# A change to a kernel

A Trainium2 kernel in raw Bass. Each change is traced through the code before it is run; then its result is given, and at the end why.

## The inputs

From the reference program:

~~~python
kernel_name = 'mk_seq_preln_d1_jaxref_r8_592c4d'
~~~

The reference program's inputs, by name, type and shape:

~~~text
L0_attn_x: float32 [4, 512, 256]
L0_attn_Wq: float32 [256, 128]
L0_attn_Wk: float32 [256, 128]
L0_attn_Wkg1: float32 [256, 16]
L0_attn_Wkg2: float32 [16, 128]
L0_attn_bkg2: float32 [128]
L0_attn_Wv: float32 [256, 256]
L0_attn_Wg: float32 [256, 256]
L0_attn_bg: float32 [256]
L0_attn_Wo: float32 [256, 256]
L0_attn_ln1_w: float32 [256]
L0_attn_ln2_w: float32 [256]
L0_attn_W1: float32 [256, 704]
L0_attn_W3: float32 [256, 704]
L0_attn_W2: float32 [704, 256]
L0_ffn_gate_w: float32 [256, 8]
L0_ffn_gate_b: float32 [8]
L0_ffn_fc1_w: float32 [8, 256, 1024]
L0_ffn_fc1_b: float32 [8, 1024]
L0_ffn_fc2_w: float32 [8, 1024, 256]
L0_ffn_fc2_b: float32 [8, 256]
L0_ffn_alpha: float32 [8]
~~~

## The kernel

This version passes the check below. Parts that the changes do not touch are left out, as marked.

~~~python
from contextlib import ExitStack
import concourse.bass as bass
from concourse import mybir
F32 = mybir.dt.float32
F32R = mybir.dt.float32r
BF16 = mybir.dt.bfloat16
I32 = mybir.dt.int32
U32 = mybir.dt.uint32
ALU = mybir.AluOpType
ACT = mybir.ActivationFunctionType
AX = mybir.AxisListType
P = 128
LN_EXP = "natural_log_exp_and_others"
def build(nc, x, Wq, Wk, Wkg1, Wkg2, bkg2, Wv, Wg, bg, Wo, ln1_w, ln2_w, W1, W3, W2,
          gate_w, gate_b, fc1_w, fc1_b, fc2_w, fc2_b, alpha, out):
    B, L, D = x.shape
    HK = Wq.shape[1]
    H = 16
    KD = HK // H
    HD = D // H
    MLP = W1.shape[1]
    E, _, F = fc1_w.shape
    T = B * L
    TT = L // P
    KB = D // P
    MB = -(-MLP // P)
    MLAST = MLP - (MB - 1) * P
    FB = F // P
    DB = P // H
# ... lines 30 to 34 left out
    PAIR = 2
    TILE = PAIR * P
    NV = E * FB + 2 * KB + 1
    COLS = T // P + 4 * PAIR
# ... lines 39 to 47 left out
    with ExitStack() as ctx:
# ... lines 49 to 53 left out
        def sem(name):
            return ctx.enter_context(nc.semaphore(name))
        ring = [psum("ring0", [P, L]), psum("ring1", [P, L])]
        mix_ps = psum("mix_ps", [P, TT, D])
        up_ps = [psum("up0_ps", [P, L]), psum("up1_ps", [P, L])]
# ... lines 59 to 71 left out
        def s1(name, shape, dt=F32):
            return sb(name, shape, dt, one)
        xin = s1("xin", [P, TT, D])
# ... lines 75 to 104 left out
        y_keep = s1("y_keep", [P, TT, D])
        x_keep = s1("x_keep", [P, TT, D])
        x1x = s1("x1x", [P, TT, D])
        gate_sb = s1("gate_sb", [P, KB, E])
        gb_bc = s1("gb_bc", [P, E])
        al_bc = s1("al_bc", [P, E])
        earlier = s1("earlier", [P, P], BF16)
        ones_bf = s1("ones_bf", [P, P], BF16)
# ... lines 113 to 122 stand in the diff
        logit = s1("logit", [P, TT, E])
        top = s1("top", [P, TT, 8])
        topi = s1("topi", [P, TT, 8], U32)
        topf = s1("topf", [P, TT, 2])
        chosen = s1("chosen", [P, 2, TT, E])
        picked = s1("picked", [P, 2, TT, E])
        mask = s1("mask", [P, TT, E], BF16)
# ... lines 130 to 139 stand in the diff
        over = s1("over", [P, E, T // TILE])
# ... lines 141 to 153 left out
        o_sb = s1("o_sb", [P, TT, H, HD])
        o_sq = s1("o_sq", [P, TT, H, HD])
        ogT = [s1(f"ogT{i}", [P, KB, L], F32R) for i in range(2)]
        x1 = s1("x1", [P, TT, D])
# ... lines 158 to 200 left out
        w_mlp = sem("w_mlp")
# ... lines 202 to 207 left out
        y_ready = sem("y_ready")
# ... lines 209 to 227 left out
        v_lo = sem("v_lo")
# ... lines 229 to 235 stand in the diff
        qs_ready = sem("qs_ready")
        qs_used = sem("qs_used")
        o_copied = sem("o_copied")
# ... lines 239 to 247 left out
        x1_ready = sem("x1_ready")
        x1x_ready = sem("x1x_ready")
        x1_squares = sem("x1_squares")
# ... lines 251 to 265 left out
        ln2_stat = sem("ln2_stat")
# ... lines 267 to 271 left out
        x3T_ps = sem("x3T_ps")
# ... lines 273 to 278 stand in the diff
        slot_ps = sem("slot_ps")
        record_ready = sem("record_ready")
# ... lines 281 to 318 left out
        def late(eng, s, v):
            if not (isinstance(v, int) and v <= 0):
                settled(eng, s, v)
        def settled(eng, s, v):
            eng.wait_ge(s, v)
            if not isinstance(v, int):
                eng.sem_inc(passed[eng.engine], 1)
# ... lines 326 to 332 left out
        def _(sp):
# ... lines 334 to 354 left out
            sp.dma_start(raw_2[0:MLAST, MB - 1, :], W2[(MB - 1) * P:MLP, :]).then_inc(ld_w2, 16)
            sp.dma_start(b2_bc[:], fc2_b.partition_broadcast(P)).then_inc(ld_small, 16)
            sp.wait_ge(pads_set, 4)
            sp.dma_start(table_view, fill[:]).then_inc(filled, 16)
            def store(b):
                settled(sp, x2_ready, 2 * (b + 1))
# ... lines 361 to 374 stand in the diff
                if e == 0:
                    sp.wait_ge(qs_used, HD * B)
                else:
                    sp.wait_ge(ew1_split, e)
                sp.dma_start(raw_e1[:], fc1_w[e].rearrange("(k p) n -> p k n", p=P)).then_inc(ld_e1, 16)
# ... lines 380 to 386 left out
        def _(pool):
# ... lines 388 to 395 left out
            nc.gpsimd.affine_select(out=ident[:], in_=ident[:], compare_op=ALU.not_equal, fill=1.0, base=0,
                                    pattern=[[-1, P]], channel_multiplier=1).then_inc(const_ready, 1)
            nc.gpsimd.affine_select(out=spread_f[:].rearrange("p j (h k) -> p j h k", k=KD),
                                    in_=spread_f[:].rearrange("p j (h k) -> p j h k", k=KD),
                                    compare_op=ALU.is_equal, fill=0.0, base=0,
                                    pattern=[[-H, DB], [-1, H], [0, KD]], channel_multiplier=1).then_inc(const_ready, 1)
            nc.gpsimd.affine_select(out=gather_k[:], in_=gather_k[:], compare_op=ALU.is_ge, fill=0.0, base=0,
                                    pattern=[[-KD, H]], channel_multiplier=1).then_inc(const_ready, 1)
            pool.wait_ge(const_ready, 3)
            nc.gpsimd.affine_select(out=gather_k[:], in_=gather_k[:], compare_op=ALU.is_ge, fill=0.0, base=KD - 1,
                                    pattern=[[KD, H]], channel_multiplier=-1).then_inc(const_ready, 1)
            nc.gpsimd.affine_select(out=earlier[:], in_=earlier[:], compare_op=ALU.is_gt, fill=0.0, base=0,
                                    pattern=[[1, P]], channel_multiplier=-1).then_inc(const_ready, 1)
            nc.gpsimd.iota(eight[:], pattern=[[1, E]], base=0, channel_multiplier=0,
# ... lines 410 to 428 stand in the diff
                    settled(pool, q_ready, b + 1)
                late(pool, qs_used, HD * b + d - 1)
                nc.gpsimd.tensor_tensor(qs[d % 2][:], state[d % 2][:], q_sb[:], ALU.mult).then_inc(qs_ready, 1)
            def write_records(b):
                settled(pool, record_ready, b + 1)
                pool.wait_ge(filled, 16)
                for k in range(2):
                    for t in range(TT):
                        nc.gpsimd.indirect_dma_start(
                            out=table_dram, out_offset=bass.IndirectOffsetOnAxis(ap=where[:, k, t:t + 1], axis=0),
# ... lines 439 to 457 stand in the diff
                    settled(pool, xt_ready, i)
                nc.gpsimd.tensor_copy(row_in[:], table[:, bass.ds(PAIR * i, PAIR), 0]).then_inc(row_in_ready, 1)
                settled(pool, row_in_ready, i + 1)
# ... lines 461 to 497 left out
            settled(pool, gathered, 16 * PAIR * (last + 4))
            settled(pool, added, 16 * PAIR * (last + 1))
        @block.tensor
        def _(pe):
# ... lines 502 to 514 stand in the diff
                for kb in range(KB):
# ... lines 516 to 526 left out
                for kb in range(KB):
# ... lines 528 to 533 stand in the diff
                        if isinstance(b, int) and b == 0:
# ... lines 535 to 552 left out
            def spread_v(b, d):
                if d < 2:
                    pe.wait_ge(g_ready, 2 * b + d + 1)
                else:
                    pe.wait_ge(kv_ready, HD * b + d - 1)
                if d == 0 and isinstance(b, int) and b == 0:
                    pe.wait_ge(spread_ready, 1)
                m, j = divmod(d, DB)
                nc.tensor.matmul(ring[d % 2][:], spread[:, j, :], vT[0][:, m, :], start=True, stop=False)
                nc.tensor.matmul(ring[d % 2][:], spread[:, j, :], vT[1][:, m, :],
                                 start=False, stop=True).then_inc(vrep_ps, 1)
            def sum_keys(b, d):
# ... lines 565 to 584 stand in the diff
                    for kb in range(KB):
                        last = product(res_ps[:, t, :], [z[:, kb, t * P:(t + 1) * P] for z in ogT],
                                       [w[:, kb, :] for w in wo], kb == 0, kb == KB - 1)
                    last.then_inc(wo_ps, 1)
            def mlp_in(b):
                pe.wait_ge(zn2_ready, TT * (b + 1))
                for kb in range(KB):
                    for t in range(TT):
                        last = nc.tensor.transpose(up_ps[kb][:, t * P:(t + 1) * P], zn2[:, t, kb * P:(kb + 1) * P], ident[:])
                    last.then_inc(zn2T_ps, 1)
                pe.wait_ge(zn2T_lo, KB * (b + 1))
# ... lines 596 to 609 left out
            def mlp_down(b, f):
                pe.wait_ge(hT_lo, MB * b + f + 1)
                if f == 0:
                    pe.wait_ge(x1_ready, 2 * (b + 1))
                K = P if f < MB - 1 else MLAST
                for t in range(TT):
                    last = product(res_ps[:, t, :], [z[0:K, t * P:(t + 1) * P] for z in hT[f % 2]],
# ... lines 617 to 649 stand in the diff
                    if d % 2 == 0:
                        mlp_up(b, f)
                    else:
                        mlp_gate(b, f)
                        if f >= 1:
# ... lines 655 to 677 stand in the diff
            def turn(i, first=False):
# ... lines 679 to 721 left out
        def _(act):
# ... lines 723 to 725 left out
            def attn_norm(b):
                act.wait_ge(ln_var, TT * (b + 1))
                nc.scalar.activation(small[:, 0, :], mv[:, :, 1], ACT.Ln, bias=eps[:, 0:1]).then_inc(ln_rstd, 1)
                act.wait_ge(ln_rstd, 3 * b + 1)
                nc.scalar.activation(small[:, 1, :], small[:, 0, :], ACT.Exp, scale=-1.0).then_inc(ln_rstd, 1)
                nc.scalar.activation(small[:, 2, :], small[:, 0, :], ACT.Exp, scale=-0.5).then_inc(ln_rstd, 1)
                act.wait_ge(ln_ms, b + 1)
# ... lines 733 to 743 stand in the diff
                late(act, qs_ready, HD * b)
                nc.scalar.copy(q_sb[:], ring[1][:]).then_inc(q_ready, 1)
                act.wait_ge(z_ps, b + 1)
                late(act, lsig_ready, b)
                nc.scalar.activation(soft[:], ring[0][:], ACT.Abs, bias=cols[:, BK_C:BK_C + 1]).then_inc(z_abs, 1)
                act.wait_ge(z_abs, b + 1)
                nc.scalar.activation(soft[:], soft[:], ACT.Exp, scale=-1.0).then_inc(z_exp, 1)
# ... lines 751 to 753 left out
                late(act, kv_ready, HD * b)
                nc.scalar.mul(k_sb[:], ring[1][:], SCALE).then_inc(k_ready, 1)
# ... lines 756 to 761 stand in the diff
            def head_norm(b):
                act.wait_ge(gn_var, b + 1)
                nc.scalar.activation(o_sum[:, 2], o_sum[:, 1], ACT.Ln, scale=1.0 / HD, bias=eps[:, 0:1]).then_inc(gn_ln, 1)
                act.wait_ge(gn_ln, b + 1)
                nc.scalar.activation(o_sum[:, 3], o_sum[:, 2], ACT.Exp, scale=-0.5).then_inc(gn_rstd, 1)
            def out_proj(b):
                for kb in range(KB):
                    act.wait_ge(ogT_ps, KB * b + kb + 1)
# ... lines 770 to 778 stand in the diff
                for kb in range(KB):
                    act.wait_ge(zn2T_ps, KB * b + kb + 1)
                    nc.scalar.activation(ogT[0][:, kb, :], up_ps[kb][:], ACT.Copy,
                                         scale=cols[:, LN2_C + kb:LN2_C + kb + 1]).then_inc(zn2T_hi, 1)
            def silu_gate(b):
                act.wait_ge(g_ready, 2 * (b + 1))
                late(act, og_ready, b)
                nc.scalar.activation(silu_g[:], g_sb[:], ACT.Silu).then_inc(silu_ready, 1)
            def mlp(b, f):
                act.wait_ge(h1_ps, MB * b + f + 1)
                if f > 0:
                    act.wait_ge(prod_ready, MB * b + f)
                nc.scalar.activation(act1[:], up_ps[0][:], ACT.Silu).then_inc(act1_ready, 1)
                act.wait_ge(prod_ready, MB * b + f + 1)
# ... lines 793 to 811 stand in the diff
                if i == 1:
                    act.wait_ge(pads_set, 2)
                nc.scalar.copy(w[0][:], raw[:]).then_inc(w_mlp_hi, 1)
# ... lines 815 to 837 stand in the diff
            def gelu(i, e, first=False):
# ... lines 839 to 865 left out
        def _(dve):
# ... lines 867 to 872 left out
            def attn_norm(b):
                dve.wait_ge(ld_x, 16 * (b + 1))
                for t in range(TT):
                    V.bn_stats(stats[:, t, :], xin[:, t, :]).then_inc(ln_stat, 1)
                for t in range(TT):
                    settled(dve, ln_stat, TT * b + t + 1)
                    V.bn_aggr(mv[:, t, :], stats[:, t, :]).then_inc(ln_var, 1)
# ... lines 880 to 886 stand in the diff
                dve.wait_ge(ln_rms, 2 * b + 2)
                late(dve, znT_ps, KB * b)
                for t in range(TT):
                    dve.wait_ge(y_ready, TT * b + t + 1)
                    V.tensor_scalar(zn[:, t, :], y[:, t, :], small[:, 5, t:t + 1], None, ALU.mult).then_inc(zn_ready, 1)
            def attn_split(b):
                for kb in range(KB):
# ... lines 894 to 906 stand in the diff
            def attn_gate(b):
                late(dve, silu_ready, b)
                for m in range(2):
                    dve.wait_ge(g_ps, 2 * b + m + 1)
                    V.tensor_tensor(g_sb[:, 2 * m:2 * m + 2, :], ring[m][:].rearrange("p (t d) -> p t d", d=D),
                                    bg_bc[:].unsqueeze(1).broadcast_to([P, 2, D]), ALU.add).then_inc(g_ready, 1)
            def scan(b, d):
                n = HD * b + d
                dve.wait_ge(vrep_ps, n + 1)
                if d == 0:
                    dve.wait_ge(k_ready, b + 1)
                    dve.wait_ge(decay_ready, b + 1)
                late(dve, state_ready, n - 1)
                V.tensor_tensor(kv[d % 2][:], ring[d % 2][:], k_sb[:], ALU.mult).then_inc(kv_ready, 1)
# ... lines 921 to 945 stand in the diff
                dve.wait_ge(gn_chain, 4 * b + 4)
                V.tensor_tensor(o3, o3, over_d(sm[:, 3]), ALU.mult).then_inc(og_ready, 1)
            def out_proj(b):
                for kb in range(KB):
# ... lines 950 to 960 stand in the diff
                dve.wait_ge(x1_ready, 2 * (b + 1))
                for t in range(TT):
                    V.tensor_scalar(zn2[:, t, :], x1[:, t, :], rms[:, 1, t:t + 1], None, ALU.mult).then_inc(zn2_ready, 1)
                for kb in range(KB):
                    dve.wait_ge(zn2T_hi, KB * b + kb + 1)
                    V.scalar_tensor_tensor(ogT[1][:, kb, :], up_ps[kb][:], cols[:, LN2_C + kb:LN2_C + kb + 1],
                                           ogT[0][:, kb, :].bitcast(F32), ALU.mult, ALU.subtract).then_inc(zn2T_lo, 1)
            def mlp(b, f):
                dve.wait_ge(act1_ready, MB * b + f + 1)
                dve.wait_ge(h3_ps, MB * b + f + 1)
                late(dve, hT_lo, MB * b + f)
                V.tensor_tensor(prod[:], up_ps[1][:], act1[:], ALU.mult).then_inc(prod_ready, 1)
                dve.wait_ge(hT_hi, MB * b + f + 1)
                V.tensor_tensor(hT[f % 2][1][:], prod[:], hT[f % 2][0][:].bitcast(F32), ALU.subtract).then_inc(hT_lo, 1)
            def residual(b):
                dve.wait_ge(hT_used, MB * (b + 1))
                dve.wait_ge(x1x_ready, b + 1)
                late(dve, x2_stored, 16 * b)
# ... lines 979 to 1047 stand in the diff
            dve.wait_ge(ld_qk, 48)
            V.tensor_copy(wqk[0][:], raw_qk[:]).then_inc(split_raw, 1)
            kg1_in = raw_kg1[:].unsqueeze(2).broadcast_to([P, KB, P // LOWRANK, LOWRANK])
# ... lines 1051 to 1062 left out
            V.tensor_copy(wg[0][:], raw_g[:]).then_inc(split_raw, 1)
            dve.wait_ge(split_raw, 4)
# ... lines 1065 to 1071 stand in the diff
                scan(0, d)
                if d in (3, 6, 9):
# ... lines 1074 to 1103 stand in the diff
            V.tensor_tensor(over[:], up_ps[1][:, 0:E].unsqueeze(2).broadcast_to([P, E, T // TILE]),
                            tile_steps[:].unsqueeze(1).broadcast_to([P, E, T // TILE]), ALU.is_gt).then_inc(bounds_chain, 1)
            dve.wait_ge(bounds_chain, 2)
            V.tensor_reduce(tiles_f[:], over[:], AX.X, ALU.add).then_inc(bounds_chain, 1)
            dve.wait_ge(bounds_chain, 3)
            V.tensor_scalar(tiles_f[:], tiles_f[:], float(MIN_TILES), None, ALU.max).then_inc(bounds_chain, 1)
# ... lines 1110 to 1198 left out
~~~

## The check

Each version is built for the chip and then run in the instruction-level simulator with its race detector on. The run must end, and the outputs must be finite and agree with the reference within bounds. A version can fail by a data race, a semaphore race, a deadlock, NaN or inf, wrong values, a read of memory that it has not written, or a refusal by the build. The simulator fills memory that was never written with NaN and refuses most reads of bytes that still belong to an earlier tile. The race detector takes semaphore waits and drains, with what follows from them, as order. Queue order serves between TensorE's matmuls and transposes, except in the row-tile case below; on another engine it does not order a compute instruction's write after an earlier compute instruction's read, whatever the distance. It also counts as data races, when nothing orders them, two engines on one PSUM bank and 32-partition quadrant, reads included; two matmuls from different row tiles of one tiling mode into one bank and quadrant; and two Pool instructions in which different Q7 cores both read or both write the same 16 partitions, the cores being counted from each operand's start partition. A wait on an engine's compute instruction covers its earlier compute instructions. Most reads of SBUF or PSUM bytes last written under another tensor's name are refused, padding included.

## Change 1, to the kernel above

~~~diff
--- before.py
+++ after.py
@@ -113,10 +113,9 @@
         eight = s1("eight", [P, E])
         token_id = s1("token_id", [P, T // P], I32)
         tile_steps = s1("tile_steps", [P, T // TILE])
-        first_slot = s1("first_slot", [P, E])
+        first_number = s1("first_number", [P, E])
         o_sum = s1("o_sum", [P, 4, TT, H])
         rms = s1("rms", [P, 2, TT])
-        x1_sq = s1("x1_sq", [P, D])
         stats2 = s1("stats2", [P, TT, 6])
         mv2 = s1("mv2", [P, TT, 2])
         small2 = s1("small2", [P, 2, TT])
@@ -130,10 +129,11 @@
         taken = s1("taken", [P, E])
         taken_t = s1("taken_t", [P, E])
         taken_bf = s1("taken_bf", [P, E], BF16)
-        score = s1("score", [P, 6, TT])
-        pos = s1("pos", [P, 3, 2, TT])
+        scores = s1("scores", [P, 6, TT])
+        number = s1("number", [P, TT, E])
+        numbered = s1("numbered", [P, 2, TT, E])
+        pos = s1("pos", [P, 2, TT])
         pos_i = s1("pos_i", [P, 3, 2, TT], I32)
-        pos_f = s1("pos_f", [P, 2, 2, TT])
         where = s1("where", [P, 2, TT], I32)
         record = s1("record", [P, 2, TT, 4], I32)
         fill = s1("fill", [P, E * COLS, 4], I32)
@@ -229,7 +229,8 @@
         g_ps = sem("g_ps")
         g_ready = sem("g_ready")
         silu_ready = sem("silu_ready")
-        kept = sem("kept")
+        kept_y = sem("kept_y")
+        kept_x = sem("kept_x")
         vrep_ps = sem("vrep_ps")
         kv_ready = sem("kv_ready")
         state_ready = sem("state_ready")
@@ -273,6 +274,8 @@
         x3T_ready = sem("x3T_ready")
         gate_ps = sem("gate_ps")
         route_chain = sem("route_chain")
+        logits_read = sem("logits_read")
+        number_read = sem("number_read")
         score_diff = sem("score_diff")
         score_exp = sem("score_exp")
         mask_ready = sem("mask_ready")
@@ -361,14 +364,26 @@
                 sp.dma_start(out_tiles[:, bass.ds(TT * b, TT), :], x2[:]).then_inc(x2_stored, 16)
                 settled(sp, x3_ready, TT * (b + 1))
                 sp.dma_start(normed_tiles[:, bass.ds(TT * b, TT), :], x3[:]).then_inc(x3_stored, 16)
+            def keep(b):
+                settled(sp, y_ready, TT * (b + 1))
+                late(sp, x1_ready, 2 * b)
+                sp.dma_start(y_keep[:], y[:]).then_inc(kept_y, 16)
+                late(sp, x1x_ready, b)
+                sp.dma_start(x_keep[:], xin[:]).then_inc(kept_x, 16)
             def load(b):
-                settled(sp, kept, 2 * b)
+                settled(sp, kept_x, 16 * b)
                 settled(sp, zn_ready, TT * b)
                 sp.dma_start(xin[:], x_tiles[:, bass.ds(TT * b, TT), :]).then_inc(ld_x, 16)
+            keep(0)
             load(1)
-            with sp.Fori(0, B - 2) as b:
+            keep(1)
+            load(2)
+            with sp.Fori(0, B - 3) as b:
                 store(b)
-                load(b + 2)
+                keep(b + 2)
+                load(b + 3)
+            store(B - 3)
+            keep(B - 1)
             store(B - 2)
             store(B - 1)
             for e in range(E):
@@ -410,19 +425,13 @@
                            allow_small_or_imprecise_dtypes=True).then_inc(const_ready, 1)
             nc.gpsimd.iota(tile_steps[:], pattern=[[TILE, T // TILE]], base=0, channel_multiplier=0,
                            allow_small_or_imprecise_dtypes=True).then_inc(const_ready, 1)
-            nc.gpsimd.iota(first_slot[:], pattern=[[COLS, E]], base=0, channel_multiplier=0,
+            nc.gpsimd.iota(first_number[:], pattern=[[COLS * P, E]], base=0, channel_multiplier=0,
                            allow_small_or_imprecise_dtypes=True).then_inc(const_ready, 1)
             nc.gpsimd.iota(token_id[:], pattern=[[P, T // P]], base=0, channel_multiplier=1).then_inc(const_ready, 1)
             nc.gpsimd.memset(record[:], 0).then_inc(const_ready, 1)
             nc.gpsimd.memset(fill[:], 0).then_inc(pads_set, 1)
             pool.wait_ge(pads_set, 3)
             nc.gpsimd.memset(fill[:, :, 1:2], NOWHERE).then_inc(pads_set, 1)
-            def keep(b):
-                settled(pool, y_ready, TT * (b + 1))
-                late(pool, x1_ready, 2 * b)
-                nc.gpsimd.tensor_copy(y_keep[:], y[:]).then_inc(kept, 1)
-                late(pool, x1x_ready, b)
-                nc.gpsimd.tensor_copy(x_keep[:], xin[:]).then_inc(kept, 1)
             def query(b, d):
                 settled(pool, state_ready, HD * b + d + 1)
                 if d == 0:
@@ -439,19 +448,17 @@
                             in_=record[:, k, t, :], in_offset=None).then_inc(recorded, 16)
             def residual(b):
                 settled(pool, x1_ready, 2 * (b + 1))
-                settled(pool, kept, 2 * (b + 1))
+                settled(pool, kept_x, 16 * (b + 1))
                 late(pool, x2_ready, 2 * b)
                 nc.gpsimd.tensor_tensor(x1x[:], x1[:], x_keep[:], ALU.add).then_inc(x1x_ready, 1)
-            keep(0)
             for d in range(HD):
                 query(0, d)
+            residual(0)
             with pool.Fori(0, B - 1) as b:
-                residual(b)
-                keep(b + 1)
                 for d in range(HD):
                     query(b + 1, d)
                 write_records(b)
-            residual(B - 1)
+                residual(b + 1)
             write_records(B - 1)
             def fetch(i, first=False):
                 if not first:
@@ -502,13 +509,14 @@
             pe.wait_ge(ld_vec, 64)
             pe.wait_ge(const_ready, 9)
             nc.tensor.transpose(up_ps[0][:, 0:NV], vec_rows[:], ident[0:NV, 0:NV]).then_inc(vecT_ps, 1)
-            def attn_in(b):
+            def zn_turn(b):
                 pe.wait_ge(zn_ready, TT * (b + 1))
                 for kb in range(KB):
                     late(pe, kv_ready, HD * b)
                     for t in range(TT):
                         last = nc.tensor.transpose(ring[kb][:, t * P:(t + 1) * P], zn[:, t, kb * P:(kb + 1) * P], ident[:])
                     last.then_inc(znT_ps, 1)
+            def attn_in(b):
                 pe.wait_ge(znT_lo, KB * (b + 1))
                 if isinstance(b, int) and b == 0:
                     pe.wait_ge(w_attn, 2)
@@ -528,6 +536,7 @@
                     last = product(ring[1][:], [w[:, 1, kb, :] for w in wqk], [z[:, kb, :] for z in znT],
                                    kb == 0, kb == KB - 1)
                 last.then_inc(k_ps, 1)
+            def values(b):
                 for m in range(2):
                     if m == 0:
                         pe.wait_ge(z_min, b + 1)
@@ -565,20 +574,22 @@
                 pe.wait_ge(qs_ready, HD * b + d + 1)
                 if d == 0:
                     late(pe, o_copied, 2 * b)
+                    late(pe, number_read, b - 1)
                 for t in range(TT):
                     last = nc.tensor.matmul(mix_ps[:, t, d * H:(d + 1) * H], qs[d % 2][:, t * P:(t + 1) * P],
                                             gather_k[:], start=True, stop=True)
                 last.then_inc(qs_used, 1)
-            def out_proj(b):
+            def out_turn(b):
                 pe.wait_ge(og_ready, b + 1)
                 for kb in range(KB):
                     if kb == 0:
-                        late(pe, record_ready, b)
+                        late(pe, logits_read, b)
                     for t in range(TT):
                         last = nc.tensor.transpose(
                             up_ps[kb][:, t * P:(t + 1) * P],
                             o_sb[:, t].rearrange("p h d -> p (h d)")[:, kb * P:(kb + 1) * P], ident[:])
                     last.then_inc(ogT_ps, 1)
+            def out_proj(b):
                 pe.wait_ge(ogT_lo, KB * (b + 1))
                 late(pe, x2_ready, 2 * b)
                 for t in range(TT):
@@ -617,33 +628,30 @@
                                    [w[0:K, f, :] for w in w2], f == 0 and t % 2 == 0, f == MB - 1,
                                    skip_group_check=True)
                 last.then_inc(hT_used, 1)
-            def route(b):
+            def x3_turn(b):
                 pe.wait_ge(x3_ready, TT * (b + 1))
                 pe.wait_ge(prod_ready, MB * (b + 1))
                 for kb in range(KB):
                     for t in range(TT):
                         last = nc.tensor.transpose(up_ps[kb][:, t * P:(t + 1) * P], x3[:, t, kb * P:(kb + 1) * P], ident[:])
                     last.then_inc(x3T_ps, 1)
+            def gate(b):
                 pe.wait_ge(x3T_ready, KB * (b + 1))
                 for t in range(TT):
                     for kb in range(KB):
                         last = nc.tensor.matmul(up_ps[0][:, t * E:(t + 1) * E], x3T[:, kb, t * P:(t + 1) * P],
                                                 gate_sb[:, kb, :], start=kb == 0, stop=kb == KB - 1)
                 last.then_inc(gate_ps, 1)
+            def slots(b):
                 pe.wait_ge(mask_ready, 2 * b + 1)
-                for t in range(TT):
-                    dst = up_ps[1][:, t * E:(t + 1) * E]
+                pe.wait_ge(o_copied, 2 * min(b + 2, B) if isinstance(b, int) else 2 * (b + 2))
+                for t in range(TT):
+                    dst = mix_ps[:, 0, t * E:(t + 1) * E]
                     nc.tensor.matmul(dst, earlier[:], mask[:, t, :], start=True, stop=False)
                     for t2 in range(t):
                         nc.tensor.matmul(dst, ones_bf[:], mask[:, t2, :], start=False, stop=False)
                     last = nc.tensor.matmul(dst, ones_bf[:], taken_bf[:], start=False, stop=True)
                 last.then_inc(slot_ps, 1)
-            attn_in(0)
-            for d in range(HD):
-                spread_v(0, d)
-                if d >= 1:
-                    sum_keys(0, d - 1)
-            sum_keys(0, HD - 1)
             def ffn_step(b, d):
                 f = d // 2
                 if f < MB:
@@ -655,23 +663,53 @@
                             mlp_down(b, f - 1)
                 elif d == 2 * MB:
                     mlp_down(b, MB - 1)
-            pe.wait_ge(w_mlp, 4)
-            with pe.Fori(0, B - 1) as b:
-                attn_in(b + 1)
-                out_proj(b)
-                mlp_in(b)
+            def scan_and_mlp(b):
                 for d in range(HD):
                     spread_v(b + 1, d)
                     if d >= 1:
                         sum_keys(b + 1, d - 1)
                     ffn_step(b, d)
+            zn_turn(0)
+            attn_in(0)
+            values(0)
+            for d in range(HD):
+                spread_v(0, d)
+                if d >= 1:
+                    sum_keys(0, d - 1)
+            zn_turn(1)
+            sum_keys(0, HD - 1)
+            attn_in(1)
+            values(1)
+            pe.wait_ge(w_mlp, 4)
+            out_turn(0)
+            out_proj(0)
+            mlp_in(0)
+            with pe.Fori(0, B - 2) as b:
+                scan_and_mlp(b)
+                zn_turn(b + 2)
                 sum_keys(b + 1, HD - 1)
-                route(b)
+                x3_turn(b)
+                attn_in(b + 2)
+                gate(b)
+                values(b + 2)
+                out_turn(b + 1)
+                slots(b)
+                out_proj(b + 1)
+                mlp_in(b + 1)
+            scan_and_mlp(B - 2)
+            sum_keys(B - 1, HD - 1)
+            x3_turn(B - 2)
+            gate(B - 2)
+            out_turn(B - 1)
+            slots(B - 2)
             out_proj(B - 1)
             mlp_in(B - 1)
             for d in range(HD):
                 ffn_step(B - 1, d)
-            route(B - 1)
+            x3_turn(B - 1)
+            gate(B - 1)
+            pe.wait_ge(number_read, B - 1)
+            slots(B - 1)
             pe.wait_ge(mask_ready, 2 * B)
             pe.wait_ge(record_ready, B)
             nc.tensor.matmul(up_ps[1][:, 0:E], ones_bf[:], taken_bf[:], start=True, stop=True).then_inc(count_ps, 1)
@@ -733,11 +771,12 @@
                 nc.scalar.activation(small[:, 4, :], small[:, 3, :], ACT.Ln, bias=eps[:, 0:1]).then_inc(ln_rms, 1)
                 act.wait_ge(ln_rms, 2 * b + 1)
                 nc.scalar.activation(small[:, 5, :], small[:, 4, :], ACT.Exp, scale=-0.5).then_inc(ln_rms, 1)
-            def attn_in(b):
+            def zn_high(b):
                 for kb in range(KB):
                     act.wait_ge(znT_ps, KB * b + kb + 1)
                     nc.scalar.activation(znT[0][:, kb, :], ring[kb][:], ACT.Copy,
                                          scale=cols[:, LN1_C + kb:LN1_C + kb + 1]).then_inc(znT_hi, 1)
+            def attn_in(b):
                 act.wait_ge(kg1_ps, b + 1)
                 nc.scalar.copy(kg1_sb[:], ring[0][0:LOWRANK, :]).then_inc(kg1_ready, 1)
                 act.wait_ge(q_ps, b + 1)
@@ -756,6 +795,7 @@
                 act.wait_ge(lsig_ready, b + 1)
                 late(act, state_ready, HD * b)
                 nc.scalar.activation(decay[:], lsig[:], ACT.Exp, scale=1.0 / NORMALIZER).then_inc(decay_ready, 1)
+            def values(b):
                 for m in range(2):
                     act.wait_ge(v_ps, 2 * b + m + 1)
                     nc.scalar.copy(vT[0][:, m, :], ring[m][:]).then_inc(v_hi, 1)
@@ -770,9 +810,9 @@
                     nc.scalar.copy(ogT[0][:, kb, :], up_ps[kb][:]).then_inc(ogT_hi, 1)
                 act.wait_ge(x1_ready, 2 * (b + 1))
                 for t in range(TT):
-                    nc.scalar.activation(x1_sq[:], x1[:, t, :], ACT.Square,
+                    nc.scalar.activation(o_sq[:, t].rearrange("p h d -> p (h d)"), x1[:, t, :], ACT.Square,
                                          accum_out=rms[:, 0, t:t + 1]).then_inc(x1_squares, 1)
-                    act.wait_ge(x1_squares, TT * b + t + 1)
+                act.wait_ge(x1_squares, TT * (b + 1))
                 nc.scalar.activation(rms[:, 1, :], rms[:, 0, :], ACT.Ln, scale=1.0 / D, bias=eps[:, 0:1]).then_inc(rms_ln, 1)
                 act.wait_ge(rms_ln, b + 1)
                 nc.scalar.activation(rms[:, 1, :], rms[:, 1, :], ACT.Exp, scale=-0.5).then_inc(rms_ready, 1)
@@ -793,19 +833,23 @@
                 if f >= 2:
                     act.wait_ge(hT_used, MB * b + f - 1)
                 nc.scalar.copy(hT[f % 2][0][:], prod[:]).then_inc(hT_hi, 1)
-            def route(b):
+            def route_norm(b):
                 act.wait_ge(ln2_var, TT * (b + 1))
                 nc.scalar.activation(small2[:, 0, :], mv2[:, :, 1], ACT.Ln, bias=eps[:, 0:1]).then_inc(ln2_ln, 1)
                 act.wait_ge(ln2_ln, b + 1)
                 nc.scalar.activation(small2[:, 1, :], small2[:, 0, :], ACT.Exp, scale=-0.5).then_inc(ln2_rstd, 1)
+            def x3_copy(b):
                 for kb in range(KB):
                     act.wait_ge(x3T_ps, KB * b + kb + 1)
                     nc.scalar.copy(x3T[:, kb, :], up_ps[kb][:]).then_inc(x3T_ready, 1)
+            def score(b):
                 act.wait_ge(score_diff, b + 1)
-                nc.scalar.activation(score[:, 1, :], score[:, 0, :], ACT.Exp).then_inc(score_exp, 1)
+                nc.scalar.activation(scores[:, 1, :], scores[:, 0, :], ACT.Exp).then_inc(score_exp, 1)
             nc.scalar.preload_act_table_set(LN_EXP)
             attn_norm(0)
+            zn_high(0)
             attn_in(0)
+            values(0)
             silu_gate(0)
             for i, (raw, w, ld, n) in enumerate([(raw_o, wo, ld_o, 16), (raw_1, w1, ld_w1, 16), (raw_3, w3, ld_w3, 16)]):
                 act.wait_ge(ld, n)
@@ -815,23 +859,42 @@
             act.wait_ge(ld_w2, 32)
             nc.scalar.copy(w2[0][:, 0:MB - 1, :], raw_2[:, 0:MB - 1, :])
             nc.scalar.copy(w2[0][0:MLAST, MB - 1, :], raw_2[0:MLAST, MB - 1, :]).then_inc(w_mlp_hi, 1)
-            with act.Fori(0, B - 1) as b:
-                nc.scalar.preload_act_table_set(LN_EXP)
-                attn_norm(b + 1)
-                head_norm(b)
-                attn_in(b + 1)
-                out_proj(b)
+            nc.scalar.preload_act_table_set(LN_EXP)
+            attn_norm(1)
+            zn_high(1)
+            attn_in(1)
+            head_norm(0)
+            values(1)
+            out_proj(0)
+            with act.Fori(0, B - 2) as b:
                 silu_gate(b + 1)
                 for f in range(MB):
                     mlp(b, f)
                 nc.scalar.preload_act_table_set(LN_EXP)
-                route(b)
+                attn_norm(b + 2)
+                route_norm(b)
+                zn_high(b + 2)
+                x3_copy(b)
+                attn_in(b + 2)
+                head_norm(b + 1)
+                values(b + 2)
+                score(b)
+                out_proj(b + 1)
+            silu_gate(B - 1)
+            for f in range(MB):
+                mlp(B - 2, f)
+            nc.scalar.preload_act_table_set(LN_EXP)
+            route_norm(B - 2)
+            x3_copy(B - 2)
             head_norm(B - 1)
+            score(B - 2)
             out_proj(B - 1)
             for f in range(MB):
                 mlp(B - 1, f)
             nc.scalar.preload_act_table_set(LN_EXP)
-            route(B - 1)
+            route_norm(B - 1)
+            x3_copy(B - 1)
+            score(B - 1)
             def x_high(i):
                 act.wait_ge(xT_ps, i + 1)
                 nc.scalar.copy(xT[0][:], ring[0][:].rearrange("p (k t) -> p k t", k=KB)).then_inc(xT_hi, 1)
@@ -880,7 +943,7 @@
                 dve.wait_ge(ln_rstd, 3 * b + 2)
                 V.tensor_tensor(small[:, 3, :], mv[:, :, 1], small[:, 1, :], ALU.mult).then_inc(ln_ms, 1)
                 dve.wait_ge(ln_rstd, 3 * b + 3)
-                late(dve, kept, 2 * b)
+                late(dve, kept_y, 16 * b)
                 for t in range(TT):
                     V.tensor_scalar(y[:, t, :], xin[:, t, :], mv[:, t, 0:1], small[:, 2, t:t + 1],
                                     ALU.subtract, ALU.mult).then_inc(y_ready, 1)
@@ -894,13 +957,15 @@
                     dve.wait_ge(znT_hi, KB * b + kb + 1)
                     V.scalar_tensor_tensor(znT[1][:, kb, :], ring[kb][:], cols[:, LN1_C + kb:LN1_C + kb + 1],
                                            znT[0][:, kb, :].bitcast(F32), ALU.mult, ALU.subtract).then_inc(znT_lo, 1)
-            def attn_decay(b):
+            def decay_min(b):
                 dve.wait_ge(z_abs, b + 1)
                 late(dve, decay_ready, b)
                 V.tensor_scalar(lsig[:], ring[0][:], cols[:, BK_C:BK_C + 1], 0.0, ALU.add, ALU.min).then_inc(z_min, 1)
+            def decay_log(b):
                 dve.wait_ge(z_ln, b + 1)
                 dve.wait_ge(z_min, b + 1)
                 V.tensor_tensor(lsig[:], lsig[:], soft[:], ALU.subtract).then_inc(lsig_ready, 1)
+            def v_low(b):
                 for m in range(2):
                     dve.wait_ge(v_hi, 2 * b + m + 1)
                     V.tensor_tensor(vT[1][:, m, :], ring[m][:], vT[0][:, m, :].bitcast(F32), ALU.subtract).then_inc(v_lo, 1)
@@ -921,25 +986,28 @@
                 dve.wait_ge(kv_ready, n + 1)
                 late(dve, qs_ready, n - 1)
                 V.tensor_tensor_scan(state[d % 2][:], decay[:], kv[d % 2][:], 0.0, ALU.mult, ALU.add).then_inc(state_ready, 1)
-            def head_norm(b):
+            o3 = o_sb[:].rearrange("p t h d -> p (t h) d")
+            sq3 = o_sq[:].rearrange("p t h d -> p (t h) d")
+            sm = o_sum[:].rearrange("p c t h -> p c (t h)")
+            def over_d(v):
+                return v.unsqueeze(2).broadcast_to([P, TT * H, HD])
+            def take_heads(b):
                 dve.wait_ge(qs_used, HD * (b + 1))
                 late(dve, ogT_ps, KB * b)
                 for m in range(2):
                     V.tensor_copy(o_sb[:, 2 * m:2 * m + 2].rearrange("p t h d -> p t d h"),
                                   mix_ps[:, 2 * m:2 * m + 2, :].rearrange("p t (d h) -> p t d h", h=H)).then_inc(o_copied, 1)
                 dve.wait_ge(o_copied, 2 * (b + 1))
-                o3 = o_sb[:].rearrange("p t h d -> p (t h) d")
-                sq3 = o_sq[:].rearrange("p t h d -> p (t h) d")
-                sm = o_sum[:].rearrange("p c t h -> p c (t h)")
-                def over_d(v):
-                    return v.unsqueeze(2).broadcast_to([P, TT * H, HD])
                 V.tensor_reduce(sm[:, 0], o3, AX.X, ALU.add).then_inc(gn_chain, 1)
                 dve.wait_ge(gn_chain, 4 * b + 1)
                 V.scalar_tensor_tensor(o3, over_d(sm[:, 0]), -1.0 / HD, o3, ALU.mult, ALU.add).then_inc(gn_chain, 1)
+            def head_var(b):
                 dve.wait_ge(gn_chain, 4 * b + 2)
+                late(dve, x1_squares, TT * b)
                 V.tensor_tensor(sq3, o3, o3, ALU.mult).then_inc(gn_chain, 1)
                 dve.wait_ge(gn_chain, 4 * b + 3)
                 V.tensor_reduce(sm[:, 1], sq3, AX.X, ALU.add).then_inc(gn_var, 1)
+            def head_scale(b):
                 dve.wait_ge(silu_ready, b + 1)
                 V.tensor_tensor(o3, o3, silu_g[:].rearrange("p t (h d) -> p (t h) d", d=HD), ALU.mult).then_inc(gn_chain, 1)
                 dve.wait_ge(gn_rstd, b + 1)
@@ -950,11 +1018,12 @@
                     dve.wait_ge(ogT_hi, KB * b + kb + 1)
                     V.tensor_tensor(ogT[1][:, kb, :], up_ps[kb][:], ogT[0][:, kb, :].bitcast(F32),
                                     ALU.subtract).then_inc(ogT_lo, 1)
+            def residual_1(b):
                 late(dve, x1x_ready, b)
                 for m in range(2):
                     dve.wait_ge(wo_ps, TT * b + 2 * m + 2)
                     if m == 0:
-                        dve.wait_ge(kept, 2 * b + 1)
+                        dve.wait_ge(kept_y, 16 * (b + 1))
                     V.tensor_tensor(x1[:, 2 * m:2 * m + 2, :], res_ps[:, 2 * m:2 * m + 2, :],
                                     y_keep[:, 2 * m:2 * m + 2, :], ALU.add).then_inc(x1_ready, 1)
                 dve.wait_ge(rms_ready, b + 1)
@@ -979,69 +1048,78 @@
                 for m in range(2):
                     V.tensor_tensor(x2[:, 2 * m:2 * m + 2, :], res_ps[:, 2 * m:2 * m + 2, :],
                                     x1x[:, 2 * m:2 * m + 2, :], ALU.add).then_inc(x2_ready, 1)
-            RC = 34
-            def route(b):
-                c = [0]
-                def link(ins):
-                    c[0] += 1
-                    ins.then_inc(route_chain, 1)
-                    settled(dve, route_chain, RC * b + c[0])
+            RC = 28
+            def need(b, n):
+                settled(dve, route_chain, RC * b + n)
+            def route_norm(b):
                 dve.wait_ge(x2_ready, 2 * (b + 1))
                 for t in range(TT):
                     V.bn_stats(stats2[:, t, :], x2[:, t, :]).then_inc(ln2_stat, 1)
-                for t in range(TT):
-                    settled(dve, ln2_stat, TT * b + t + 1)
+                settled(dve, ln2_stat, TT * (b + 1))
+                for t in range(TT):
                     V.bn_aggr(mv2[:, t, :], stats2[:, t, :]).then_inc(ln2_var, 1)
+            def route_x3(b):
                 dve.wait_ge(ln2_rstd, b + 1)
                 late(dve, x3_stored, 16 * b)
                 for t in range(TT):
                     V.tensor_scalar(x3[:, t, :], x2[:, t, :], mv2[:, t, 0:1], small2[:, 1, t:t + 1],
                                     ALU.subtract, ALU.mult).then_inc(x3_ready, 1)
+            def choose(b):
                 dve.wait_ge(gate_ps, b + 1)
-                link(V.tensor_tensor(logit[:], up_ps[0][:, 0:TT * E].rearrange("p (t e) -> p t e", e=E),
-                                     gb_bc[:].unsqueeze(1).broadcast_to([P, TT, E]), ALU.add))
-                for t in range(TT):
-                    link(V.max(top[:, t, :], logit[:, t, :]))
-                for t in range(TT):
-                    link(V.max_index(topi[:, t, :], top[:, t, :], logit[:, t, :]))
-                V.tensor_tensor(score[:, 0, :], top[:, :, 1], top[:, :, 0], ALU.subtract).then_inc(score_diff, 1)
-                link(V.tensor_copy(topf[:], topi[:, :, 0:2]))
+                V.tensor_tensor(logit[:], up_ps[0][:, 0:TT * E].rearrange("p (t e) -> p t e", e=E),
+                                gb_bc[:].unsqueeze(1).broadcast_to([P, TT, E]), ALU.add).then_inc(logits_read, 1)
+                settled(dve, logits_read, b + 1)
+                for t in range(TT):
+                    V.max(top[:, t, :], logit[:, t, :]).then_inc(route_chain, 1)
+                need(b, 4)
+                for t in range(TT):
+                    V.max_index(topi[:, t, :], top[:, t, :], logit[:, t, :]).then_inc(route_chain, 1)
+                V.tensor_tensor(scores[:, 0, :], top[:, :, 1], top[:, :, 0], ALU.subtract).then_inc(score_diff, 1)
+                need(b, 8)
+                V.tensor_copy(topf[:], topi[:, :, 0:2]).then_inc(route_chain, 1)
+                need(b, 9)
                 for k in range(2):
-                    link(V.tensor_tensor(chosen[:, k], eight[:].unsqueeze(1).broadcast_to([P, TT, E]),
-                                         topf[:, :, k:k + 1].broadcast_to([P, TT, E]), ALU.is_equal))
+                    V.tensor_tensor(chosen[:, k], eight[:].unsqueeze(1).broadcast_to([P, TT, E]),
+                                    topf[:, :, k:k + 1].broadcast_to([P, TT, E]), ALU.is_equal).then_inc(route_chain, 1)
+                need(b, 11)
                 V.tensor_tensor(mask[:], chosen[:, 0], chosen[:, 1], ALU.add).then_inc(mask_ready, 1)
+                V.tensor_tensor(picked[:], chosen[:], al_bc[:].unsqueeze(1).unsqueeze(1).broadcast_to([P, 2, TT, E]),
+                                ALU.mult).then_inc(route_chain, 1)
+            def place(b):
                 dve.wait_ge(score_exp, b + 1)
-                link(V.tensor_scalar(score[:, 2, :], score[:, 1, :], 1.0, None, ALU.add))
-                link(V.reciprocal(score[:, 2, :], score[:, 2, :]))
-                link(V.tensor_tensor(score[:, 3, :], score[:, 1, :], score[:, 2, :], ALU.mult))
-                link(V.tensor_tensor(picked[:], chosen[:],
-                                     al_bc[:].unsqueeze(1).unsqueeze(1).broadcast_to([P, 2, TT, E]), ALU.mult))
-                link(V.tensor_reduce(score[:, 4:6, :], picked[:], AX.X, ALU.add))
+                V.tensor_scalar(scores[:, 2, :], scores[:, 1, :], 1.0, None, ALU.add).then_inc(route_chain, 1)
+                dve.wait_ge(slot_ps, b + 1)
+                V.tensor_tensor(number[:], mix_ps[:, 0, 0:TT * E].rearrange("p (t e) -> p t e", e=E),
+                                first_number[:].unsqueeze(1).broadcast_to([P, TT, E]), ALU.add).then_inc(number_read, 1)
+                need(b, 13)
+                V.reciprocal(scores[:, 2, :], scores[:, 2, :]).then_inc(route_chain, 1)
+                V.tensor_reduce(scores[:, 4:6, :], picked[:], AX.X, ALU.add).then_inc(route_chain, 1)
+                V.tensor_reduce(taken_t[:], mask[:].rearrange("p t e -> p e t"), AX.X, ALU.add).then_inc(route_chain, 1)
+                settled(dve, number_read, b + 1)
+                for k in range(2):
+                    V.tensor_tensor(numbered[:, k], chosen[:, k], number[:], ALU.mult).then_inc(route_chain, 1)
+                V.tensor_tensor(scores[:, 3, :], scores[:, 1, :], scores[:, 2, :], ALU.mult).then_inc(route_chain, 1)
+                need(b, 18)
+                V.tensor_reduce(pos[:], numbered[:], AX.X, ALU.add).then_inc(route_chain, 1)
+                V.tensor_tensor(taken[:], taken[:], taken_t[:], ALU.add).then_inc(route_chain, 1)
                 late(dve, recorded, 16 * 2 * TT * b)
-                link(V.tensor_tensor(record[:, :, :, 2].bitcast(F32), score[:, 2:4, :], score[:, 4:6, :], ALU.mult))
                 for k in range(2):
-                    link(V.tensor_copy(record[:, k, :, 0:2],
-                                       token_id[:, bass.ds(TT * b, TT)].unsqueeze(2).broadcast_to([P, TT, 2])))
-                dve.wait_ge(slot_ps, b + 1)
-                before = up_ps[1][:, 0:TT * E].rearrange("p (t e) -> p t e", e=E)
-                for k in range(2):
-                    link(V.tensor_tensor(picked[:, k], chosen[:, k], before, ALU.mult))
-                link(V.tensor_reduce(pos[:, 0], picked[:], AX.X, ALU.add))
-                for k in range(2):
-                    link(V.tensor_tensor(picked[:, k], chosen[:, k],
-                                         first_slot[:].unsqueeze(1).broadcast_to([P, TT, E]), ALU.mult))
-                link(V.tensor_reduce(pos[:, 1], picked[:], AX.X, ALU.add))
-                link(V.tensor_copy(pos_i[:, 0], pos[:, 0]))
-                link(V.tensor_scalar(pos_i[:, 1], pos_i[:, 0], P - 1, None, ALU.bitwise_and))
-                link(V.tensor_scalar(pos_i[:, 2], pos_i[:, 0], 7, None, ALU.arith_shift_right))
-                link(V.tensor_copy(pos_f[:], pos_i[:, 1:3]))
-                link(V.scalar_tensor_tensor(pos[:, 2], pos_f[:, 0], float(E * COLS), pos[:, 1], ALU.mult, ALU.add))
-                link(V.tensor_tensor(pos[:, 0], pos[:, 2], pos_f[:, 1], ALU.add))
-                V.tensor_copy(where[:], pos[:, 0]).then_inc(record_ready, 1)
-                link(V.tensor_reduce(taken_t[:], mask[:].rearrange("p t e -> p e t"), AX.X, ALU.add))
-                link(V.tensor_tensor(taken[:], taken[:], taken_t[:], ALU.add))
+                    V.tensor_copy(record[:, k, :, 0:2],
+                                  token_id[:, bass.ds(TT * b, TT)].unsqueeze(2).broadcast_to([P, TT, 2])
+                                  ).then_inc(route_chain, 1)
+                need(b, 20)
+                V.tensor_copy(pos_i[:, 0], pos[:]).then_inc(route_chain, 1)
+                V.tensor_tensor(record[:, :, :, 2].bitcast(F32), scores[:, 2:4, :], scores[:, 4:6, :],
+                                ALU.mult).then_inc(route_chain, 1)
+                need(b, 24)
+                V.tensor_scalar(pos_i[:, 1], pos_i[:, 0], P - 1, None, ALU.bitwise_and).then_inc(route_chain, 1)
+                V.tensor_scalar(pos_i[:, 2], pos_i[:, 0], 7, None, ALU.arith_shift_right).then_inc(route_chain, 1)
                 V.tensor_copy(taken_bf[:], taken[:]).then_inc(mask_ready, 1)
-                assert c[0] == RC, c[0]
+                need(b, 27)
+                V.scalar_tensor_tensor(pos[:], pos_i[:, 1], float(E * COLS), pos_i[:, 2], ALU.mult,
+                                       ALU.add).then_inc(route_chain, 1)
+                need(b, 28)
+                V.tensor_copy(where[:], pos[:]).then_inc(record_ready, 1)
             def low_part(w, raw, ready):
                 return V.tensor_tensor(w[1][:], raw, w[0][:].bitcast(F32), ALU.subtract).then_inc(ready, 1)
             attn_norm(0)
@@ -1065,7 +1143,9 @@
             low_part(wg, raw_g[:], w_attn)
             dve.wait_ge(const_ready, 2)
             V.tensor_copy(spread[:], spread_f[:]).then_inc(spread_ready, 1)
-            attn_decay(0)
+            decay_min(0)
+            decay_log(0)
+            v_low(0)
             dve.wait_ge(ld_small, 16 * 6)
             attn_gate(0)
             for d in range(HD):
@@ -1074,30 +1154,70 @@
                     i = (3, 6, 9).index(d)
                     dve.wait_ge(w_mlp_hi, i + 1)
                     low_part([wo, w1, w3][i], [raw_o, raw_1, raw_3][i][:], w_mlp)
+                elif d == 12:
+                    attn_norm(1)
             dve.wait_ge(w_mlp_hi, 4)
             V.tensor_tensor(w2[1][:, 0:MB - 1, :], raw_2[:, 0:MB - 1, :], w2[0][:, 0:MB - 1, :].bitcast(F32), ALU.subtract)
             V.tensor_tensor(w2[1][0:MLAST, MB - 1, :], raw_2[0:MLAST, MB - 1, :],
                             w2[0][0:MLAST, MB - 1, :].bitcast(F32), ALU.subtract).then_inc(w_mlp, 1)
             dve.wait_ge(const_ready, 10)
-            with dve.Fori(0, B - 1) as b:
-                attn_norm(b + 1)
-                head_norm(b)
-                attn_split(b + 1)
-                attn_decay(b + 1)
-                attn_gate(b + 1)
-                out_proj(b)
+            attn_split(1)
+            take_heads(0)
+            decay_min(1)
+            head_var(0)
+            decay_log(1)
+            v_low(1)
+            head_scale(0)
+            attn_gate(1)
+            out_proj(0)
+            residual_1(0)
+            with dve.Fori(0, B - 2) as b:
                 for d in range(HD):
                     scan(b + 1, d)
                     if d % 2 == 1 and d // 2 < MB:
                         mlp(b, d // 2)
-                residual(b)
-                route(b)
-            head_norm(B - 1)
+                    elif d == 2 * MB:
+                        attn_norm(b + 2)
+                    elif d == 2 * MB + 1:
+                        residual(b)
+                        route_norm(b)
+                    elif d == 2 * MB + 2:
+                        route_x3(b)
+                attn_split(b + 2)
+                take_heads(b + 1)
+                decay_min(b + 2)
+                head_var(b + 1)
+                decay_log(b + 2)
+                choose(b)
+                v_low(b + 2)
+                head_scale(b + 1)
+                attn_gate(b + 2)
+                out_proj(b + 1)
+                place(b)
+                residual_1(b + 1)
+            for d in range(HD):
+                scan(B - 1, d)
+                if d % 2 == 1 and d // 2 < MB:
+                    mlp(B - 2, d // 2)
+                elif d == 2 * MB + 1:
+                    residual(B - 2)
+                    route_norm(B - 2)
+                elif d == 2 * MB + 2:
+                    route_x3(B - 2)
+            take_heads(B - 1)
+            head_var(B - 1)
+            choose(B - 2)
+            head_scale(B - 1)
             out_proj(B - 1)
+            place(B - 2)
+            residual_1(B - 1)
             for f in range(MB):
                 mlp(B - 1, f)
             residual(B - 1)
-            route(B - 1)
+            route_norm(B - 1)
+            route_x3(B - 1)
+            choose(B - 1)
+            place(B - 1)
             dve.wait_ge(mask_ready, 2 * B)
             V.memset(taken[:], 1.0).then_inc(bounds_chain, 1)
             dve.wait_ge(count_ps, 1)
~~~

### Trace

1. Hunks in order.
- Names: `first_slot` becomes `first_number`, `x1_sq` goes, `score`/`pos`/`pos_f` become `scores`, `number`, `numbered` and a smaller `pos`.
- Semaphores: `kept` splits into `kept_y` and `kept_x`; `logits_read` and `number_read` are new.
- SP: `keep` becomes two SBUF-to-SBUF DMAs, and loads run one block further ahead.
- Pool: `keep` leaves, the iota step becomes `COLS * P`, and `residual` moves behind `write_records`.
- PE: `attn_in`, `out_proj` and `route` are split and reordered; `slots` moves from `up_ps[1]` to `mix_ps[:, 0]`.
- ACT: `attn_in` and `route` are split too; `o_sq` takes the squares and the per-t wait goes.
- DVE: split and reordered; the route chain shrinks from 34 to 28, with chosen waits instead of one per link.

2. SP keep and load. `keep(0)` needs `y_ready` TT. `load(1)` needs `kept_x` 16 and `zn_ready` TT. `keep(1)` needs `x1_ready` 2 and `x1x_ready` 1; both come from `residual_1(0)` and Pool `residual(0)`, ahead of the main loops. `load(2)` needs `kept_x` 32. In the loop, `load(b + 3)` follows `keep(b + 2)`, so `xin` is not overwritten under the copy. DVE's `late(dve, kept_y, 16 * b)` guards `y`, and `residual_1` waits 16*(b+1) for `y_keep`. Two `kept_y` copies cannot overlap: `keep(b+1)` needs `y_ready` from an `attn_norm` that waited for the earlier copy. The end runs `store(B - 3)`, `keep(B - 1)` and the last stores, so every block is kept once.

3. Can the new order deadlock? In middle trip b, DVE at d = 2*MB runs `attn_norm(b + 2)`. It needs `load(b + 2)` and `kept_y` 16*(b+2). Those follow `keep(b + 1)`, which needs `x1_ready` 2*(b+1) and `x1x_ready` b+1; both come from trip b-1. ACT reaches `attn_norm(b + 2)` after `mlp(b, MB-1)`, which DVE finished before that d, then `route_norm(b)`, in DVE's order. PE issues `x3_turn(b)` before `attn_in(b + 2)`, and ACT copies x3 before its own `attn_in`. `slots(b)` precedes PE `out_proj(b + 1)`, while DVE does its `out_proj(b + 1)` before `place(b)`; `slots` needs only `mask_ready` 2b+1 and `o_copied` 2*(b+2), both earlier on DVE. ACT's `score(b)` precedes its `out_proj(b + 1)`, so `place(b)` gets `score_exp`. No cycle appears, and the last trips drop only the absent blocks.

4. PSUM. `gate(b)` writes `up_ps[0]`; `out_turn(b + 1)` waits `logits_read` b+1 before reusing it. `up_ps[1]` is last read by `x3_copy`, and `gate` waited `x3T_ready` KB*(b+1). In `mix_ps`, `slots(b)` waits until `take_heads(b+1)` has read, and `sum_keys(b+2, 0)` waits `number_read` b+1. At the tail, `pe.wait_ge(number_read, B - 1)` protects the read of `place(B - 2)` from `slots(B - 1)`. Each start/stop group of `gate` and `slots` finishes before the next one in its bank begins. These close.

5. `o_sq` is now shared. ACT writes it after `x1_ready`, which follows DVE's reads of `sq3`; DVE's `head_var` waits `late(dve, x1_squares, TT * b)` before rewriting. The four squares write separate t slices and separate `rms` columns, and one wait of TT*(b+1) precedes the Ln. Safe.

6. Arithmetic. `pos` is the count before plus e*COLS*128. The low 7 bits give the partition, and the shift by 7 gives e*COLS plus the column. Then partition*E*COLS plus that column equals the old address. The integer inputs are converted and stay far below 2^24. Values agree.

7. The chain count. With TT = 4: max 1 to 4, max_index 5 to 8, topf 9, chosen 10 and 11, picked 12. In `place`: add 13, reciprocal 14, `scores[:, 4:6]` 15, `taken_t` 16, numbered 17 and 18, `scores[:, 3]` 19, pos 20, taken 21, token copies 22 and 23, pos_i 24, record weight 25, and 26, shift 27, address 28. That equals RC.

8. Each reader against its wait. need 4 covers max_index; 8 covers topf; 9 covers chosen; 11 covers mask and picked; 13 covers the reciprocal and the picked reduction. `number_read` b+1 covers numbered. need 18 covers pos and `taken_t` (16). need 20 covers pos_i and the record weight (14, 15, 19). need 24 covers the bit operations and `taken_bf` (21). 27 covers the address, and 28 covers `where`, with record 25 inside it.

9. One reader is left: `V.tensor_tensor(scores[:, 3, :], scores[:, 1, :], scores[:, 2, :], ALU.mult)`, number 19. `scores[:, 2, :]` is written by `V.reciprocal(scores[:, 2, :], scores[:, 2, :])`, number 14. Is there a wait covering 14 between them? The last `route_chain` wait is `need(b, 13)`, ahead of the reciprocal. The one wait between is `settled(dve, number_read, b + 1)`, and its increment hangs on the `number` add, issued before the reciprocal. A wait covers earlier instructions, not later ones, so 14 is uncovered; `need(b, 18)` comes one line after 19.

10. Does the gap of four instructions help? The Trainium skill's VectorE page says a same-engine read after write is not made safe by the drain, though one intervening op removed the stale read when measured. On the chip the value would then probably be right. The check, however, takes waits and drains as order and grants queue order to TensorE's matmuls and transposes, except in the row-tile case. The printed code does not lean on distance elsewhere either: pos at 20 is followed by three other instructions, and its reader still has `need(b, 20)`. The old code waited on every link between reciprocal and product.

11. Remaining places. `record` and `where` rewrites follow `late(dve, recorded, ...)`, or lie behind it. `mask` and `taken_bf` rewrites follow `slot_ps`. `pos` at 28 is rewritten after need 27, behind the pos_i read. `first_number` keeps its `const_ready` increment. All are covered.

12. Weighing. Deadlock, PSUM sharing, buffers and values all close. The uncovered pair is reciprocal to product on `scores[:, 2, :]`, present in every `place`, first at b = 0. The forecast is a data race reported there; the doubt is whether the detector accepts a write then read on one queue at that distance.

Verdict before the run: it fails with a data race (chance of passing: 38 in 100).

### Result

The version failed with a data race.

~~~text
RaceCondition: Single-core race (core 0)
READ(scores) without proper synchronization with prior op WRITE(scores) which is DVE instruction #229, but this READ is only synchronized with DVE instructions through #228.
Prior Instruction I-6132 : DVE Reciprocal out=[dt.float32@scores_set+8:[[24, 128], [1, 4]]] in=[dt.float32@scores_set+8:[[24, 128], [1, 4]]]  update:S[route_chain]++1
Current Instruction I-6139 : DVE TensorTensor out=[dt.float32@scores_set+12:[[24, 128], [1, 4]]] in=[dt.float32@scores_set+4:[[24, 128], [1, 4]], dt.float32@scores_set+8:[[24, 128], [1, 4]]] op=AluOpType.mult  update:S[route_chain]++1
~~~

## Trying a fix

Step 9 found this pair. I-6132 is the `V.reciprocal`, DVE #229, and I-6139 the product into `scores[:, 3, :]`, synchronized only through #228, the `number` add. A repair must put a wait covering chain count 14, or an explicit drain, before the product; `need(b, 18)` already exists one line too late.

~~~diff
--- before.py
+++ after.py
@@ -1099,6 +1099,6 @@
                 for k in range(2):
                     V.tensor_tensor(numbered[:, k], chosen[:, k], number[:], ALU.mult).then_inc(route_chain, 1)
+                need(b, 18)
                 V.tensor_tensor(scores[:, 3, :], scores[:, 1, :], scores[:, 2, :], ALU.mult).then_inc(route_chain, 1)
-                need(b, 18)
                 V.tensor_reduce(pos[:], numbered[:], AX.X, ALU.add).then_inc(route_chain, 1)
                 V.tensor_tensor(taken[:], taken[:], taken_t[:], ALU.add).then_inc(route_chain, 1)
~~~

`need(b, 18)` now precedes the product and covers the reciprocal at 14, while still covering `numbered` for `pos` and `taken_t` for `taken`. The product stays number 19, so `RC` is 28 and `need(b, 20)` still orders the record weight. The wait counts only increments issued before it, so no deadlock arises. The remaining risk is a second race in the reordered blocks that this report hid; the other printed chain readers are covered. Chance of passing: 85 in 100.

The patched version passed the check.

The run confirms that the race is gone and that no second fault lay behind it in this check; the patched version was not run on a chip. The patch cures the fault, since the added order is real and `RC` stays 28. The product now also waits for both `numbered` instructions, 17 and 18, where 14 would do. The printed code shows no other place to mend.

## Why change 1 failed

The check's text decides the case: waits and drains are order, and queue order serves between TensorE's matmuls and transposes, except in the row-tile case, so distance on the DVE queue orders nothing here. In the kernel before the change the same lines stood inside `link(...)`, which waited after each increment.

On a chip, the VectorE page measures stale same-engine reads without a semaphore and says one intervening DVE op removed them. Four stand here, so the value would likely be right; this was not run.

The trace in hindsight. The forecast was right, and by the right cause; step 9 decided it. Recounted, the chain gives 12 increments in `choose` and 16 in `place`, 28 in all, and four instructions lie between reciprocal and product. The result settles the doubt in step 12: the detector did not accept that distance on the DVE queue for this read after a write. The message does not name the `place` call that met it, but #229, counted over the DVE compute instructions, is the reciprocal at b = 0. The patched version leaves the buffers, the PSUM sharing and the block order of steps 2 to 5 as they were, and it passed.

To carry over. When a chain that waited after every link is thinned to a few numbered waits, list for each read the increment number of its last writer, and for each write the earlier reads and writes of the same bytes. Check that each pair is ordered by a wait of at least that number, by a wait on another semaphore whose increment sits on that instruction, on a later compute instruction of the same engine or on an instruction that itself waited for one of these, or by a drain. A wait on another semaphore covers only what was issued up to its own increment.
